# Re-timing the projection, output and x1 transpose slots of the fused attention and FFN layer, with some waits and issue orders adjusted

A Trainium2 kernel in raw Bass, reviewed for correctness before it was run.

## The reference

~~~python
import numpy as np
import jax
import jax.numpy as jnp
def _softmax(x, axis=-1):
    return jax.nn.softmax(x, axis=axis)
def _gelu(x):
    return jax.nn.gelu(x, approximate=True)
def _silu(x):
    return jax.nn.silu(x)
def _sigmoid(x):
    return jax.nn.sigmoid(x)
def _layernorm(x, axis=-1, eps=1e-05):
    m = jnp.mean(x, axis=axis, keepdims=True)
    v = jnp.var(x, axis=axis, keepdims=True)
    return (x - m) / jnp.sqrt(v + eps)
def _scatter_add(tgt, idx, src, axis=0):
    return tgt.at[idx].add(src)
def _segment_sum(src, seg, n):
    return jax.ops.segment_sum(src, seg, n)
kernel_name = 'mk_seq_postln_d1_jaxref_r4_8824c0'
def setup_inputs(seed: int=0):
    np.random.seed(seed)
    _w = jnp.asarray
    def _L0_attn_setup():
        import jax, jax.numpy as jnp
        import numpy as np
        D_MODEL = 256
        NUM_HEADS = 16
        HEAD_DIM = D_MODEL // NUM_HEADS
        EPS = 1e-08
        key = jax.random.key(seed)
        ks = jax.random.split(key, 6)
        B, T = (4, 512)
        s = 0.02
        return {'x': jax.random.normal(ks[0], (B, T, D_MODEL), dtype=jnp.float32), 'Wq': jax.random.normal(ks[1], (D_MODEL, D_MODEL), dtype=jnp.float32) * s, 'Wk': jax.random.normal(ks[2], (D_MODEL, D_MODEL), dtype=jnp.float32) * s, 'Wv': jax.random.normal(ks[3], (D_MODEL, D_MODEL), dtype=jnp.float32) * s, 'Wo': jax.random.normal(ks[4], (D_MODEL, D_MODEL), dtype=jnp.float32) * s, 'bo': jnp.zeros((D_MODEL,), dtype=jnp.float32)}
    _L0_attn_in = _L0_attn_setup()
    def _L0_ffn_setup():
        import jax, jax.numpy as jnp
        import numpy as np
        DIM = 256
        HIDDEN = 768
        SCALE = 1.0 / 127.0
        def _dequant(w_int, dtype):
            return w_int.astype(dtype) * jnp.asarray(SCALE, dtype)
        key = jax.random.key(seed)
        k_x, k_g, k_u, k_d = jax.random.split(key, 4)
        x = jax.random.normal(k_x, (4, 512, DIM), dtype=jnp.float32)
        w_gate = jax.random.randint(k_g, (HIDDEN, DIM), -127, 128, dtype=jnp.int32)
        w_up = jax.random.randint(k_u, (HIDDEN, DIM), -127, 128, dtype=jnp.int32)
        w_down = jax.random.randint(k_d, (DIM, HIDDEN), -127, 128, dtype=jnp.int32)
        return {'x': x, 'w_gate': w_gate, 'w_up': w_up, 'w_down': w_down}
    _L0_ffn_in = _L0_ffn_setup()
    _d = {'L0_attn_x': _L0_attn_in['x'], 'L0_attn_Wq': _L0_attn_in['Wq'], 'L0_attn_Wk': _L0_attn_in['Wk'], 'L0_attn_Wv': _L0_attn_in['Wv'], 'L0_attn_Wo': _L0_attn_in['Wo'], 'L0_attn_bo': _L0_attn_in['bo'], 'L0_ffn_w_gate': _L0_ffn_in['w_gate'], 'L0_ffn_w_up': _L0_ffn_in['w_up'], 'L0_ffn_w_down': _L0_ffn_in['w_down']}
    _x0 = _d['L0_attn_x']
    _d['L0_attn_x'] = jax.random.normal(jax.random.fold_in(jax.random.key(seed), 1), (8, 512, 256), dtype=_x0.dtype)
    del _x0
    return _d
def reference(L0_attn_x, L0_attn_Wq, L0_attn_Wk, L0_attn_Wv, L0_attn_Wo, L0_attn_bo, L0_ffn_w_gate, L0_ffn_w_up, L0_ffn_w_down):
    def _L0_attn_ref(x, Wq, Wk, Wv, Wo, bo):
        import jax, jax.numpy as jnp
        import numpy as np
        D_MODEL = 256
        NUM_HEADS = 16
        HEAD_DIM = D_MODEL // NUM_HEADS
        EPS = 1e-08
        B, T, _ = x.shape
        H, D = (NUM_HEADS, HEAD_DIM)
        scale = jnp.sqrt(jnp.asarray(D, dtype=x.dtype))
        q = (x @ Wq.T).reshape(B, T, H, D).transpose(0, 2, 1, 3)
        k = (x @ Wk.T).reshape(B, T, H, D).transpose(0, 2, 1, 3)
        v = (x @ Wv.T).reshape(B, T, H, D).transpose(0, 2, 1, 3)
        s = jnp.einsum('bhtd,bhsd->bhts', q, k) / scale
        m = jnp.max(s, axis=-1, keepdims=True)
        e = jnp.exp(s - m)
        num = jnp.einsum('bhts,bhsd->bhtd', e, v)
        den = jnp.sum(e, axis=-1, keepdims=True) + EPS
        out = (num / den).transpose(0, 2, 1, 3).reshape(B, T, H * D)
        return out @ Wo.T + bo
    def _L0_ffn_ref(x, w_gate, w_up, w_down):
        import jax, jax.numpy as jnp
        import numpy as np
        DIM = 256
        HIDDEN = 768
        SCALE = 1.0 / 127.0
        def _dequant(w_int, dtype):
            return w_int.astype(dtype) * jnp.asarray(SCALE, dtype)
        wg = _dequant(w_gate, x.dtype)
        wu = _dequant(w_up, x.dtype)
        wd = _dequant(w_down, x.dtype)
        gate = jnp.einsum('bsd,hd->bsh', x, wg)
        up = jnp.einsum('bsd,hd->bsh', x, wu)
        h = jax.nn.silu(gate) * up
        return jnp.einsum('bsh,dh->bsd', h, wd)
    x = L0_attn_x
    x = _layernorm(x + _L0_attn_ref(x, L0_attn_Wq, L0_attn_Wk, L0_attn_Wv, L0_attn_Wo, L0_attn_bo), axis=-1)
    x = _layernorm(x + _L0_ffn_ref(x, L0_ffn_w_gate, L0_ffn_w_up, L0_ffn_w_down), axis=-1)
    return x
_drawn_inputs = setup_inputs
def setup_inputs(seed=0):
    import zlib
    import numpy as np
    out = dict(_drawn_inputs(seed))
    spreads = {'L0_attn_bo': (0.0, 0.29)}
    factors = {'L0_attn_Wq': 8.0, 'L0_attn_Wk': 8.0, 'L0_attn_Wv': 8.0, 'L0_attn_Wo': 8.0}
    for name, (base, spread) in spreads.items():
        noise = np.random.default_rng([zlib.crc32(name.encode()), seed]).standard_normal(out[name].shape)
        drawn = base * np.exp(spread * noise) if base else spread * noise
        out[name] = jnp.asarray(drawn.astype(out[name].dtype))
    for name, factor in factors.items():
        out[name] = (out[name] * factor).astype(out[name].dtype)
    return out
~~~

## The kernel before

This version passed the check below.

~~~python
from contextlib import ExitStack
import concourse.bass as bass
from concourse import mybir
F32 = mybir.dt.float32
F32R = mybir.dt.float32r
BF16 = mybir.dt.bfloat16
I32 = mybir.dt.int32
ACT = mybir.ActivationFunctionType
ALU = mybir.AluOpType
AX = mybir.AxisListType
P = 128
NB, T, D = 8, 512, 256
H, DH = 16, 16
HID = 768
TT = T // P
CT = D // P
NH = HID // P
QUADS = H // 4
SLOTS = H * TT
Q_TERMS = (0, 0, 0, 1, 1, 2)
K_TERMS = (0, 1, 2, 0, 1, 0)
KQ = 16 * len(Q_TERMS)
KM = KQ + 3
RING = 2
EPS_DEN = 1e-8
EPS_LN = 1e-5
W_SCALE = 1.0 / 127.0
LEAD = 28
PVLAG = 3
MLAG = 6
S_XT = (0, 3)
S_QK = (5, 9, 20, 25)
S_QK2 = (7, 11, 21, 27)
S_V = (17, 19, 23, 24)
S_TURN = (1, 1, 4, 4)
S_BACK = (8, 8)
S_OUT = (12, 13, 15, 16)
S_X1T = (28, 28)
FREE = [_s for _s in range(31, SLOTS) if _s % 4 != 2]
S_UP = FREE[0:18]
S_DOWN = (FREE[18], FREE[18], FREE[19], FREE[19], FREE[20],
          FREE[21], FREE[21], FREE[22], FREE[22], FREE[23])
PR_AT = {("xt", 0): 0, ("xt", 1): 1}
for _s, _key in sorted([(S_QK2[m], ("qk", m)) for m in range(4)] + [(S_V[2 * k + 1], ("v", k)) for k in range(2)]):
    PR_AT[_key] = len(PR_AT)
RM_ORDER = []
for _s in range(SLOTS):
    RM_ORDER.append(("tile", _s))
    if _s % 16 == MLAG - 1:
        RM_ORDER.append(("turn", (_s // 16 - 1) % QUADS))
RM_AT = {key: n for n, key in enumerate(RM_ORDER)}
RM_PER = len(RM_ORDER)
def rm_at(nb, key):
    if nb == NB:
        return -1
    return RM_AT[key] - (nb > 0 or RM_AT[key] > MLAG)
def turn_at(b, nb, Q):
    if Q < QUADS - 1:
        return b, rm_at(nb, ("turn", Q))
    return b + 1, rm_at(nb + 1, ("turn", Q))
def project_slot(n, s):
    if n >= 0 or s < S_V[0]:
        return s
    return s - (SLOTS - LEAD + 1 - S_V[0]) if s > SLOTS - LEAD else -9
def rowmax_of(i, n, s):
    ahead, tile = divmod(s + LEAD, SLOTS)
    return i + ahead, n + ahead, tile
W_TASKS = 4 + 3 * 3
def layer_program(nc, x, wq, wk, wv, wo, bo, wg, wu, wd, out):
    with ExitStack() as ctx:
        def sb(name, shape, dt):
            return ctx.enter_context(nc.sbuf_tensor(name, shape, dt))
        def sem(name):
            return ctx.enter_context(nc.semaphore(name))
        ident = sb("ident", [P, P], F32)
        identb = sb("identb", [P, P], BF16)
        wqT, wkT, wvT, woT = (sb(n, [P, 2, CT, D], F32R) for n in ("wqT", "wkT", "wvT", "woT"))
        wgT = sb("wgT", [P, CT, HID], F32R)
        wuT = sb("wuT", [P, CT, HID], F32R)
        wdT = sb("wdT", [P, NH, D], F32R)
        bo_rows = sb("bo_rows", [P, D], F32)
        minus_half = sb("minus_half", [P, TT], F32)
        eps_ln = sb("eps_ln", [P, TT], F32)
        zeros = sb("zeros", [P, T], BF16)
        x_in = sb("x_in", [P, TT, D], F32)
        ones = sb("ones", [3, T], BF16)
        parts = sb("parts", [P, 4, 3, T], BF16)
        qs = [sb(f"qs{n}", [KM, H, T], BF16) for n in range(2)]
        ks = [sb(f"ks{n}", [KM, H, T], BF16) for n in range(2)]
        v1 = [sb(f"v1_{n}", [P, TT, H, 2 * DH], F32) for n in range(2)]
        negmax = sb("negmax", [P, 2, 4, TT], F32)
        mrest = sb("mrest", [P, 2, 16], F32)
        mparts = sb("mparts", [P, 2, 64], BF16)
        mrows = sb("mrows", [P, P], BF16)
        e = sb("e", [P, RING, 4, T], F32)
        oT = sb("oT", [P, QUADS, T], F32)
        den = sb("den", [P, 2, H], F32)
        rden = sb("rden", [P, 2, H], F32)
        att = sb("att", [P, TT, D], F32)
        res = sb("res", [P, TT, D], F32)
        stats = sb("stats", [P, 2, TT, 6], F32)
        mv = sb("mv", [P, 2, TT, 2], F32)
        veps = sb("veps", [P, 2, TT], F32)
        rstd = sb("rstd", [P, 2, TT], F32)
        x1h = sb("x1h", [P, CT, T], F32R)
        x1l = sb("x1l", [P, CT, T], F32R)
        xTh, xTl = x1h, x1l
        th = sb("th", [P, 2, T], F32)
        hf = sb("hf", [P, 2, T], F32)
        rest = hf
        hh = sb("hh", [P, NH, T], F32R)
        hl = sb("hl", [P, NH, T], F32R)
        attTh, attTl = hh[:, 0:CT, :], hl[:, 0:CT, :]
        w_stage = oT[:, :, :].rearrange("p q (a c) -> p q a c", a=2)
        i_stage = [e[:, :, :, :].rearrange("p r j t -> p (r j t)")[:, k * 1536:(k + 1) * 1536] for k in range(2)]
        i_stage.append(att[:, :, :].rearrange("p a c -> p (a c)"))
        rm_ps = ctx.enter_context(nc.psum_tensor("rm_ps", [P, 2, T], F32))
        sc_ps = ctx.enter_context(nc.psum_tensor("sc_ps", [P, 2, T], F32))
        pv_ps = ctx.enter_context(nc.psum_tensor("pv_ps", [P, T], F32))
        pr_ps = ctx.enter_context(nc.psum_tensor("pr_ps", [P, T], F32))
        fi_ps = ctx.enter_context(nc.psum_tensor("fi_ps", [P, 2, T], F32))
        w_in = [sem(f"w_in{n}") for n in range(2)]
        w_flt = sem("w_flt")
        ready = sem("ready")
        ready_d = sem("ready_d")
        w_done, wl_done = sem("w_done"), sem("wl_done")
        ones_in = sem("ones_in")
        x_landed = sem("x_landed")
        bo_landed = sem("bo_landed")
        pr_full = sem("pr_full")
        xth_done, xtl_done = sem("xth_done"), sem("xtl_done")
        p1_done, r_done, p2_done, p3_done = sem("p1_done"), sem("r_done"), sem("p2_done"), sem("p3_done")
        stacked = [sem(f"stacked{m}") for m in range(2)]
        v_done = sem("v_done")
        rm_full, rm_free = sem("rm_full"), sem("rm_free")
        m_step, m_split = sem("m_step"), sem("m_split")
        mrow_in = [sem(f"mrow_in{q}") for q in range(QUADS)]
        sc_full, exp_done = sem("sc_full"), sem("exp_done")
        pv_done, ot_done = sem("pv_done"), sem("ot_done")
        fi_full = [sem(f"fi_full{k}") for k in range(2)]
        norm_step, att_done = sem("norm_step"), sem("att_done")
        ath_done, atl_done = sem("ath_done"), sem("atl_done")
        res_landed, res_bo = sem("res_landed"), sem("res_bo")
        r1_done, r2_done = sem("r1_done"), sem("r2_done")
        st_done, mv_done = sem("st_done"), sem("mv_done")
        ve_done, rs_done = sem("ve_done"), sem("rs_done")
        x1_done, x1h_done, x1l_done = sem("x1_done"), sem("x1h_done"), sem("x1l_done")
        th_done, pg_done, hf_done, hh_done, hl_done = (
            sem("th_done"), sem("pg_done"), sem("hf_done"), sem("hh_done"), sem("hl_done"))
        y_done, stored = sem("y_done"), sem("stored")
        def fi_tasks(bank, b, k):
            return b * 12 + (W_TASKS + 1 - bank) // 2 + k // 2
        def w_halves(n, half, bank):
            w = (wqT, wkT, wvT, woT)[n][:, half]
            if n >= 2:
                return [(w, bank.rearrange("p (c o) -> p c o", c=CT))]
            return [(w[:, c, :].rearrange("p (m d h) -> p m h d", m=2, h=8),
                     bank[:, c * D:(c + 1) * D].rearrange("p (m h d) -> p m h d", m=2, h=8)) for c in range(CT)]
        def iterations(eng, body):
            def live(i):
                return 0 <= i + 1 < NB, 0 <= i < NB, 0 <= i - 1 < NB
            for i in range(-1, 2):
                body(i, i % 2, live(i), i)
            end = 2 + (NB - 4) // 2 * 2
            with eng.Fori(1, end // 2) as pair:
                body(2 * pair, 0, (True,) * 3, 2)
                body(2 * pair + 1, 1, (True,) * 3, 3)
            for i in range(end, NB + 1):
                body(i, i % 2, live(i), i)
        block = ctx.enter_context(nc.Block())
        @block.sync
        def _(sp):
            sp.dma_start(x_in[:, :, :], x[0].rearrange("(t p) c -> p t c", p=P)).then_inc(x_landed, 16)
            for k, w in enumerate((wq, wk, wv, wo)):
                sp.dma_start(w_stage[:, k], w.rearrange("(a p) c -> p a c", p=P)).then_inc(w_in[0], 16)
            for stage, w in zip(i_stage[:2], (wg, wu)):
                sp.dma_start(stage.bitcast(I32).rearrange("p (a c) -> p a c", c=D),
                             w.rearrange("(a p) c -> p a c", p=P)).then_inc(w_in[1], 16)
            for k in range(2):
                dst = i_stage[2][:, 0:HID] if k == 0 else res[:, :, :].rearrange("p a c -> p (a c)")[:, 0:HID]
                sp.dma_start(dst.bitcast(I32), wd[k * P:(k + 1) * P, :]).then_inc(w_in[1], 16)
            sp.dma_start(bo_rows[:, :], bo.rearrange("(a n) -> a n", a=1).broadcast_to([P, D])).then_inc(bo_landed, 16)
            sp.wait_ge(ready_d, 1)
            for n in range(2):
                sp.dma_start(ks[n][KQ:KM, :, :], ones[:, :].unsqueeze(1).broadcast_to([3, H, T])).then_inc(ones_in, 16)
            def stack(b, par, m):
                sp.wait_ge(p3_done, 4 * b + 2 * m + 2)
                for which, dst, terms in ((0, qs, Q_TERMS), (1, ks, K_TERMS)):
                    for n, part in enumerate(terms):
                        sp.dma_start(dst[par][16 * n:16 * n + 16, 8 * m:8 * m + 8, :], parts[:, 2 * m + which, part, :])\
                          .then_inc(stacked[m], 16)
            def mrow(b, nb, par, Q):
                tb, at = turn_at(b, nb, Q)
                sp.wait_ge(rm_free, RM_PER * tb + at + 1)
                sp.dma_start(qs[par][KQ:KM, 4 * Q:4 * Q + 4, :], mrows[64 * (Q % 2):64 * (Q % 2) + 48, :])\
                  .then_inc(mrow_in[Q], 16)
            def body(i, par, live, n):
                project, attend, finish = live
                if n + 2 < NB:
                    sp.wait_ge(pr_full, 8 * (i + 1) + CT)
                    sp.dma_start(x_in[:, :, :], x[i + 2].rearrange("(t p) c -> p t c", p=P)).then_inc(x_landed, 16)
                if n >= 2:
                    store(i - 2)
                if finish:
                    if n >= 2:
                        sp.wait_ge(stored, 16 * (i - 1))
                    else:
                        sp.wait_ge(w_done, W_TASKS)
                    sp.dma_start(res[:, :, :], x[i - 1].rearrange("(t p) c -> p t c", p=P)).then_inc(res_landed, 16)
                if attend:
                    mrow(i, n, par, 1)
                if project:
                    stack(i + 1, 1 - par, 0)
                if attend:
                    mrow(i, n, par, 2)
                if project:
                    stack(i + 1, 1 - par, 1)
                if attend:
                    mrow(i, n, par, 3)
                if project:
                    mrow(i + 1, n + 1, 1 - par, 0)
            def store(b):
                sp.wait_ge(y_done, b + 1)
                sp.dma_start(out[b].rearrange("(t p) c -> p t c", p=P), res[:, :, :]).then_inc(stored, 16)
            iterations(sp, body)
            store(NB - 1)
            sp.wait_ge(stored, 16 * NB)
        @block.gpsimd
        def _(pool):
            nc.gpsimd.memset(ident[:, :], 0.0).then_inc(ready, 1)
            pool.wait_ge(ready, 1)
            nc.gpsimd.affine_select(out=ident[:, :], in_=ident[:, :], compare_op=ALU.not_equal, fill=1.0,
                                    base=0, pattern=[[-1, P]], channel_multiplier=1).then_inc(ready, 1)
            nc.gpsimd.memset(minus_half[:, :], -0.5)
            nc.gpsimd.memset(eps_ln[:, :], EPS_LN)
            nc.gpsimd.memset(zeros[:, :], 0.0)
            nc.gpsimd.memset(mparts[:, :, :], 0.0).then_inc(ready, 1)
            for n in range(2):
                nc.gpsimd.memset(v1[n][:, :, :, DH:], 1.0).then_inc(ready, 1)
            pool.wait_ge(ready, 5)
            def split(b, m):
                pool.wait_ge(r_done, 4 * b + m + 1)
                nc.gpsimd.tensor_tensor(parts[:, m, 1, :], rest[:, m % 2, :], zeros[:, :], ALU.add).then_inc(p2_done, 1)
                pool.wait_ge(p2_done, 4 * b + m + 1)
                nc.gpsimd.tensor_tensor(parts[:, m, 2, :], rest[:, m % 2, :], parts[:, m, 1, :],
                                        ALU.subtract).then_inc(p3_done, 1)
            def max_parts(b, Q, n):
                k = Q % 2
                step = 3 * (QUADS * b + Q)
                m = negmax[:, k].rearrange("p j t -> p (j t)")
                pool.wait_ge(rm_free, RM_PER * b + rm_at(n, ("tile", 16 * Q + 15)) + 1)
                nc.gpsimd.tensor_tensor(mparts[:, k, 0:16], m, zeros[:, 0:16], ALU.add).then_inc(m_step, 1)
                pool.wait_ge(m_step, step + 1)
                nc.gpsimd.tensor_tensor(mrest[:, k, :], m, mparts[:, k, 0:16], ALU.subtract).then_inc(m_step, 1)
                pool.wait_ge(m_step, step + 2)
                nc.gpsimd.tensor_tensor(mparts[:, k, 16:32], mrest[:, k, :], zeros[:, 0:16], ALU.add).then_inc(m_step, 1)
                pool.wait_ge(m_step, step + 3)
                nc.gpsimd.tensor_tensor(mparts[:, k, 32:48], mrest[:, k, :], mparts[:, k, 16:32],
                                        ALU.subtract).then_inc(m_split, 1)
            def rsqrt(b, k):
                pool.wait_ge(mv_done, 2 * b + k + 1)
                nc.gpsimd.tensor_tensor(veps[:, k, :], mv[:, k, :, 1], eps_ln[:, :], ALU.add).then_inc(ve_done, 1)
                pool.wait_ge(ve_done, 2 * b + k + 1)
                nc.gpsimd.tensor_tensor(rstd[:, k, :], veps[:, k, :], minus_half[:, :], ALU.pow).then_inc(rs_done, 1)
            def body(i, par, live, n):
                project, attend, finish = live
                for s in range(SLOTS):
                    if n >= 2 and s == 3:
                        rsqrt(i - 2, 1)
                    if finish and s == 4:
                        if n == 1:
                            pool.wait_ge(bo_landed, 16)
                        pool.wait_ge(res_landed, 16 * i)
                        for t in range(TT):
                            last = nc.gpsimd.tensor_tensor(res[:, t, :], res[:, t, :], bo_rows[:, :], ALU.add)
                        last.then_inc(res_bo, 1)
                    if finish and s == S_OUT[3] + 3:
                        rsqrt(i - 1, 0)
                    ps = project_slot(n, s)
                    if project and ps - 3 in S_QK2:
                        split(i + 1, S_QK2.index(ps - 3))
                    b, nb, tile = rowmax_of(i, n, s)
                    if tile % 16 == 0:
                        if tile and 0 <= nb < NB:
                            max_parts(b, tile // 16 - 1, nb)
                        elif tile == 0 and 0 < nb <= NB:
                            max_parts(b - 1, QUADS - 1, nb - 1)
                    if finish and s - 4 in S_UP[2::3]:
                        k = S_UP[2::3].index(s - 4)
                        pool.wait_ge(hh_done, NH * (i - 1) + k + 1)
                        nc.gpsimd.tensor_tensor(hl[:, k, :], hf[:, k % 2, :], hh[:, k, :].bitcast(F32),
                                                ALU.subtract).then_inc(hl_done, 1)
            iterations(pool, body)
            rsqrt(NB - 1, 1)
        @block.scalar
        def _(act):
            def copy(dst, src):
                return nc.scalar.activation(dst, src, ACT.Copy)
            def weights(n0, n1):
                for n in range(n0, n1):
                    act.wait_ge(fi_full[n % 2], n // 2 + 1)
                    bank = fi_ps[:, n % 2, :]
                    if n < 4:
                        for dst, src in w_halves(n, 0, bank):
                            last = copy(dst, src)
                        last.then_inc(w_done, 1)
                        continue
                    if n < 10:
                        r = (n - 4) % 3
                        dst = (wgT if n < 7 else wuT)[:, :, 256 * r:256 * r + 256]
                        bank = bank.rearrange("p (c o) -> p c o", c=CT)
                    else:
                        dst = wdT[:, 2 * (n - 10):2 * (n - 10) + 2, :]
                        bank = bank.rearrange("p (a o) -> p a o", a=2)
                    copy(dst, bank).then_inc(w_done, 1)
            def body(i, par, live, n):
                project, attend, finish = live
                if n == -1:
                    weights(0, 4)
                for s in range(SLOTS):
                    if n == -1 and s == SLOTS - LEAD + 4:
                        weights(4, W_TASKS)
                    if attend:
                        j, kt, Q = s % 4, s // 4 % TT, s // 16
                        if j == 0 and (n > 0 or s // 4 >= RING):
                            act.wait_ge(pv_done, 16 * i + s // 4 - RING + 1)
                        act.wait_ge(sc_full, SLOTS * i + s + 1)
                        nc.scalar.activation(e[:, s // 4 % RING, j, :], sc_ps[:, s % 2, :], ACT.Exp, scale=0.25)\
                            .then_inc(exp_done, 1)
                        if s >= 16 + PVLAG and s % 16 == PVLAG:
                            ot_copy(i, s // 16 - 1, n)
                    ps = project_slot(n, s)
                    if project and ps - 1 in S_XT:
                        k = S_XT.index(ps - 1)
                        act.wait_ge(pr_full, 8 * (i + 1) + k + 1)
                        copy(xTh[:, k, :], pr_ps[:, :]).then_inc(xth_done, 1)
                    if project and ps - 1 in S_QK2:
                        m = S_QK2.index(ps - 1)
                        act.wait_ge(pr_full, 8 * (i + 1) + PR_AT["qk", m] + 1)
                        if n > -1:
                            act.wait_ge(stacked[m // 2], 192 * (i + 1))
                        copy(parts[:, m, 0, :], pr_ps[:, :]).then_inc(p1_done, 1)
                    if project and ps - 1 in S_V[1::2]:
                        k = S_V[1::2].index(ps - 1)
                        act.wait_ge(pr_full, 8 * (i + 1) + PR_AT["v", k] + 1)
                        copy(v1[1 - par][:, 2 * k:2 * k + 2, :, 0:DH],
                             pr_ps[:, :].rearrange("p (t h d) -> p t h d", t=2, h=H)).then_inc(v_done, 1)
                    if not finish:
                        continue
                    if s == S_BACK[0] + 1:
                        for k in range(CT):
                            act.wait_ge(fi_full[k], fi_tasks(k, i - 1, 4) + 1)
                            copy(attTh[:, k, :], fi_ps[:, k, :]).then_inc(ath_done, 1)
                    if s == S_X1T[0] + 1:
                        for k in range(CT):
                            act.wait_ge(fi_full[k], fi_tasks(k, i - 1, 8) + 1)
                            copy(x1h[:, k, :], fi_ps[:, k, :]).then_inc(x1h_done, 1)
                    if s - 1 in S_UP[1::3]:
                        k = S_UP[1::3].index(s - 1)
                        act.wait_ge(fi_full[0], fi_tasks(0, i - 1, 10 + 2 * k) + 1)
                        if k >= 2 or n > 1:
                            act.wait_ge(hf_done, NH * (i - 1) + k - 1)
                        nc.scalar.activation(th[:, k % 2, :], fi_ps[:, 0, :], ACT.Tanh, scale=0.5 * W_SCALE)\
                            .then_inc(th_done, 1)
                    if s - 3 in S_UP[2::3]:
                        k = S_UP[2::3].index(s - 3)
                        act.wait_ge(hf_done, NH * (i - 1) + k + 1)
                        copy(hh[:, k, :], hf[:, k % 2, :]).then_inc(hh_done, 1)
                if attend:
                    ot_copy(i, QUADS - 1, n)
            def ot_copy(i, Q, n):
                act.wait_ge(pv_done, 16 * i + 4 * Q + 4)
                if Q == 0 and n > 0:
                    act.wait_ge(att_done, TT * i)
                copy(oT[:, Q, :], pv_ps[:, :]).then_inc(ot_done, 1)
            iterations(act, body)
        @block.vector
        def _(dve):
            nc.vector.memset(ones[:, :], 1.0).then_inc(ready_d, 1)
            dve.wait_ge(ready, 2)
            nc.vector.tensor_copy(identb[:, :], ident[:, :]).then_inc(ready_d, 1)
            for n in range(4):
                dve.wait_ge(w_done, n + 1)
                for (low, src), (high, _) in zip(w_halves(n, 1, fi_ps[:, n % 2, :]), w_halves(n, 0, fi_ps[:, n % 2, :])):
                    last = nc.vector.tensor_tensor(low, src, high.bitcast(F32), ALU.subtract)
                last.then_inc(wl_done, 1)
            def low_half(bank, high, low, done):
                nc.vector.tensor_tensor(low, bank, high.bitcast(F32), ALU.subtract).then_inc(done, 1)
            def stats_of(b, k, src, t0):
                for t in (t0, t0 + 1):
                    last = nc.vector.bn_stats(stats[:, k, t, :], src[:, t, :])
                last.then_inc(st_done, 1)
            def mean_var(b, k):
                for t in range(TT):
                    last = nc.vector.bn_aggr(mv[:, k, t, :], stats[:, k, t, :])
                last.then_inc(mv_done, 1)
            def normalise(b, k, buf, done):
                dve.wait_ge(rs_done, 2 * b + k + 1)
                for t in range(TT):
                    last = nc.vector.tensor_scalar(buf[:, t, :], buf[:, t, :], mv[:, k, t, 0:1], rstd[:, k, t:t + 1],
                                                   ALU.subtract, ALU.mult)
                last.then_inc(done, 1)
            def rowmax(b, nb, tile):
                j, t, Q = tile // TT % 4, tile % TT, tile // 16
                if nb < NB:
                    at = rm_at(nb, ("tile", tile))
                    dve.wait_ge(rm_full, RM_PER * b + at + 1)
                    if tile % 16 == 0 and (Q >= 2 or nb > 0):
                        dve.wait_ge(m_split, QUADS * b + Q - 1)
                    nc.vector.tensor_reduce(negmax[:, Q % 2, j, t:t + 1], rm_ps[:, at % 2, :], AX.X, ALU.max,
                                            negate=True).then_inc(rm_free, 1)
                if tile % 16 == MLAG - 1:
                    if Q:
                        m_out(b, nb, Q - 1)
                    elif nb:
                        m_out(b - 1, nb - 1, QUADS - 1)
            def m_out(b, nb, Q):
                tb, at = turn_at(b, nb, Q)
                dve.wait_ge(rm_full, RM_PER * tb + at + 1)
                if Q >= 2 or nb > 0:
                    dve.wait_ge(mrow_in[(Q + 2) % 4], 16 * b + (16 if Q >= 2 else 0))
                r = 64 * (Q % 2)
                nc.vector.tensor_copy(mrows[r:r + 48, :], rm_ps[:, at % 2, :].bitcast(BF16)[r:r + 48, 0:P])\
                    .then_inc(rm_free, 1)
            def body(i, par, live, n):
                project, attend, finish = live
                b = i - 1
                for s in range(SLOTS):
                    if n == -1 and s == SLOTS - LEAD + 2:
                        dve.wait_ge(w_in[1], 64)
                        for stage in (i_stage[0], i_stage[1], i_stage[2][:, 0:HID],
                                      res[:, :, :].rearrange("p a c -> p (a c)")[:, 0:HID]):
                            nc.vector.tensor_copy(stage, stage.bitcast(I32)).then_inc(w_flt, 1)
                    if finish and s == S_OUT[3] + 3:
                        dve.wait_ge(st_done, 4 * b + 2)
                    if n >= 2 and s == 2:
                        dve.wait_ge(st_done, 4 * (i - 2) + 4)
                    rb, nb, tile = rowmax_of(i, n, s)
                    if 0 <= nb < NB or (nb == NB and tile == MLAG - 1):
                        rowmax(rb, nb, tile)
                    if n >= 2:
                        norm2(i - 2, s)
                    if finish and s == S_OUT[3] + 3:
                        mean_var(b, 0)
                    ps = project_slot(n, s)
                    if project and ps - 1 in S_XT:
                        k = S_XT.index(ps - 1)
                        dve.wait_ge(xth_done, CT * (i + 1) + k + 1)
                        low_half(pr_ps[:, :], xTh[:, k, :], xTl[:, k, :], xtl_done)
                    if project and ps - 2 in S_QK2:
                        m = S_QK2.index(ps - 2)
                        dve.wait_ge(p1_done, 4 * (i + 1) + m + 1)
                        if m >= 2 or n > -1:
                            dve.wait_ge(p3_done, 4 * (i + 1) + m - 1)
                        nc.vector.tensor_tensor(rest[:, m % 2, :], pr_ps[:, :], parts[:, m, 0, :],
                                                ALU.subtract).then_inc(r_done, 1)
                    if not finish:
                        continue
                    for t in range(TT):
                        if s - 1 - t % 2 == S_TURN[t]:
                            attention(b, t, n)
                    if s == S_BACK[0] + 2:
                        for k in range(CT):
                            dve.wait_ge(ath_done, CT * b + k + 1)
                            low_half(fi_ps[:, k, :], attTh[:, k, :], attTl[:, k, :], atl_done)
                    if s - 1 in S_OUT[1::2]:
                        k = S_OUT[1::2].index(s - 1)
                        dve.wait_ge(fi_full[k], fi_tasks(k, b, 6) + 1)
                        if k == 0:
                            dve.wait_ge(res_bo, b + 1)
                        half = res[:, 2 * k:2 * k + 2, :].rearrange("p a c -> p (a c)")
                        nc.vector.tensor_tensor(half, fi_ps[:, k, :], half, ALU.add).then_inc(r1_done, 1)
                    if s - 2 in S_OUT[1::2]:
                        k = S_OUT[1::2].index(s - 2)
                        dve.wait_ge(r1_done, 2 * b + k + 1)
                        stats_of(b, 0, res, 2 * k)
                    if s == S_OUT[3] + 6:
                        normalise(b, 0, res, x1_done)
                    if s == S_X1T[0] + 2:
                        for k in range(CT):
                            dve.wait_ge(x1h_done, CT * b + k + 1)
                            low_half(fi_ps[:, k, :], x1h[:, k, :], x1l[:, k, :], x1l_done)
                    if s - 2 in S_UP[1::3]:
                        k = S_UP[1::3].index(s - 2)
                        dve.wait_ge(th_done, NH * b + k + 1)
                        nc.vector.scalar_tensor_tensor(th[:, k % 2, :], th[:, k % 2, :], 1.0, fi_ps[:, 0, :],
                                                       ALU.add, ALU.mult).then_inc(pg_done, 1)
                    if s - 2 in S_UP[2::3]:
                        k = S_UP[2::3].index(s - 2)
                        dve.wait_ge(fi_full[1], fi_tasks(1, b, 11 + 2 * k) + 1)
                        dve.wait_ge(pg_done, NH * b + k + 1)
                        if k == 0 and project:
                            dve.wait_ge(p3_done, 4 * (i + 1) + 4)
                        if k >= 2 or n > 1:
                            dve.wait_ge(hl_done, NH * b + k - 1)
                        nc.vector.tensor_tensor(hf[:, k % 2, :], fi_ps[:, 1, :], th[:, k % 2, :],
                                                ALU.mult).then_inc(hf_done, 1)
                if finish:
                    for k in range(2):
                        down(i, b, k, n)
            def norm2(b, s):
                if s in (0, 1):
                    dve.wait_ge(r2_done, 2 * b + s + 1)
                    stats_of(b, 1, res, 2 * s)
                if s == 2:
                    mean_var(b, 1)
                if s == 5:
                    normalise(b, 1, res, y_done)
            def attention(b, t, n):
                bank = fi_ps[:, t % 2, :].rearrange("p (h c) -> p h c", c=2 * DH)
                dve.wait_ge(fi_full[t % 2], fi_tasks(t % 2, b, t) + 1)
                nc.vector.tensor_scalar(den[:, t % 2, :], bank[:, :, DH], EPS_DEN, None, ALU.add)\
                    .then_inc(norm_step, 1)
                dve.wait_ge(norm_step, 8 * b + 2 * t + 1)
                nc.vector.reciprocal(rden[:, t % 2, :], den[:, t % 2, :]).then_inc(norm_step, 1)
                dve.wait_ge(norm_step, 8 * b + 2 * t + 2)
                nc.vector.tensor_tensor(att[:, t, :].rearrange("p (h d) -> p h d", d=DH), bank[:, :, 0:DH],
                                        rden[:, t % 2, :].unsqueeze(2).broadcast_to([P, H, DH]),
                                        ALU.mult).then_inc(att_done, 1)
            def down(i, b, k, n):
                dve.wait_ge(fi_full[k], fi_tasks(k, b, 22) + 1)
                nc.vector.scalar_tensor_tensor(
                    res[:, 2 * k:2 * k + 2, :].rearrange("p a c -> p (a c)"), fi_ps[:, k, :], 0.5 * W_SCALE ** 3,
                    res[:, 2 * k:2 * k + 2, :].rearrange("p a c -> p (a c)"), ALU.mult, ALU.add).then_inc(r2_done, 1)
            iterations(dve, body)
            for s in range(6):
                if s == 2:
                    dve.wait_ge(st_done, 4 * NB)
                norm2(NB - 1, s)
        @block.tensor
        def _(pe):
            mm = nc.tensor.matmul
            def weights(n0, n1):
                for n in range(n0, n1):
                    if n >= 2:
                        pe.wait_ge(w_done, n - 1)
                        pe.wait_ge(wl_done, min(n - 1, 4))
                    bank = fi_ps[:, n % 2, :]
                    for c in range(4):
                        if n < 4:
                            src = w_stage[:, n, c % 2, (c // 2) * P:(c // 2 + 1) * P]
                        elif n < 10:
                            r = (n - 4) % 3
                            src = i_stage[(n - 4) // 3].rearrange("p (a c) -> p a c", c=D)[
                                :, 2 * r + c % 2, (c // 2) * P:(c // 2 + 1) * P]
                        else:
                            half = (i_stage[2], res[:, :, :].rearrange("p a c -> p (a c)"))[c % 2]
                            hid = 2 * (n - 10) + c // 2
                            src = half[:, hid * P:(hid + 1) * P]
                        last = nc.tensor.transpose(bank[:, c * P:(c + 1) * P], src, ident[:, :])
                    last.then_inc(fi_full[n % 2], 1)
            def halves(out_, left, right, which):
                steps = [(a, b_, c) for a, b_ in ((1, 0), (0, 1), (0, 0)) for c in range(CT)]
                for k in which:
                    a, b_, c = steps[k]
                    last = mm(out_, left(a, c), right(b_, c), start=(k == 0), stop=(k == 5))
                return last
            def rowmax(b, nb, tile, par):
                j, t, Q = tile // TT % 4, tile % TT, tile // 16
                if nb < NB:
                    at = rm_at(nb, ("tile", tile))
                    if tile % 32 == 0:
                        pe.wait_ge(stacked[tile // 32], 192 * (b + 1))
                    if nb > 0 or at >= 2:
                        pe.wait_ge(rm_free, RM_PER * b + at - 1)
                    h = 4 * Q + j
                    mm(rm_ps[:, at % 2, :], qs[par][0:KQ, h, t * P:(t + 1) * P], ks[par][0:KQ, h, :],
                       start=True, stop=True).then_inc(rm_full, 1)
                if tile % 16 == MLAG - 1:
                    if Q:
                        m_turn(b, nb, Q - 1)
                    elif nb:
                        m_turn(b - 1, nb - 1, QUADS - 1)
            def m_turn(b, nb, Q):
                tb, at = turn_at(b, nb, Q)
                pe.wait_ge(m_split, QUADS * b + Q + 1)
                pe.wait_ge(rm_free, RM_PER * tb + at - 1)
                if nb == 0 and Q == 0:
                    pe.wait_ge(ready_d, 2)
                nc.tensor.transpose(rm_ps[:, at % 2, :].bitcast(BF16)[:, 0:P],
                                    mparts[:, :, :].rearrange("p a m -> p (a m)"), identb[:, :]).then_inc(rm_full, 1)
            def body(i, par, live, n):
                project, attend, finish = live
                b = i - 1
                if n == -1:
                    pe.wait_ge(ready, 2)
                    pe.wait_ge(w_in[0], 64)
                    weights(0, 4)
                    pe.wait_ge(wl_done, 4)
                for s in range(SLOTS):
                    if n == -1 and s == SLOTS - LEAD + 4:
                        pe.wait_ge(w_flt, 4)
                        weights(4, W_TASKS)
                    rb, nb, tile = rowmax_of(i, n, s)
                    if 0 <= nb < NB or (nb == NB and tile == MLAG - 1):
                        rowmax(rb, nb, tile, par if nb == n else 1 - par)
                    if attend:
                        j, kt, Q = s % 4, s // 4 % TT, s // 16
                        h = 4 * Q + j
                        if n == 0 and s == 0:
                            pe.wait_ge(ready, 5)
                            pe.wait_ge(ones_in, 32)
                        if s % 16 == 0:
                            pe.wait_ge(mrow_in[Q], 16 * (i + 1))
                        if n > 0 or s >= 2:
                            pe.wait_ge(exp_done, SLOTS * i + s - 1)
                        mm(sc_ps[:, s % 2, :], ks[par][0:KM, h, kt * P:(kt + 1) * P], qs[par][0:KM, h, :],
                           start=True, stop=True).then_inc(sc_full, 1)
                        if s >= 3 + PVLAG and (s - 3 - PVLAG) % 4 == 0:
                            product(i, par, (s - 3 - PVLAG) // 4, n)
                    ps = project_slot(n, s)
                    if project and ps in S_XT:
                        k = S_XT.index(ps)
                        if k == 0:
                            pe.wait_ge(x_landed, 16 * (i + 2))
                            if n > -1:
                                pe.wait_ge(r_done, 4 * (i + 1))
                        else:
                            pe.wait_ge(xtl_done, CT * (i + 1) + k)
                        for t in range(TT):
                            last = nc.tensor.transpose(pr_ps[:, t * P:(t + 1) * P], x_in[:, t, k * P:(k + 1) * P],
                                                       ident[:, :])
                        last.then_inc(pr_full, 1)
                    if project and (ps in S_QK or ps in S_QK2):
                        first = ps in S_QK
                        m = (S_QK if first else S_QK2).index(ps)
                        if first:
                            pr_free(i, ("qk", m))
                        w = (wqT, wkT)[m % 2]
                        last = halves(pr_ps[:, :], lambda a, c: w[:, a, c, (m // 2) * P:(m // 2 + 1) * P],
                                      lambda a, c: (xTh, xTl)[a][:, c, :], range(0, 3) if first else range(3, 6))
                        if not first:
                            last.then_inc(pr_full, 1)
                    if project and ps in S_V:
                        t = S_V.index(ps)
                        if t % 2 == 0:
                            pr_free(i, ("v", t // 2))
                        last = halves(pr_ps[:, (t % 2) * D:(t % 2 + 1) * D],
                                      lambda a, c: (xTh, xTl)[a][:, c, t * P:(t + 1) * P],
                                      lambda a, c: wvT[:, a, c, :], range(6))
                        if t % 2:
                            last.then_inc(pr_full, 1)
                    if not finish:
                        continue
                    for t in range(TT):
                        if s == S_TURN[t]:
                            if t == 0:
                                pe.wait_ge(ot_done, QUADS * i)
                            if t >= 2:
                                pe.wait_ge(att_done, TT * b + t - 1)
                            elif n > 1:
                                pe.wait_ge(r2_done, 2 * (b - 1) + t + 1)
                            elif t == 0:
                                pe.wait_ge(w_done, W_TASKS)
                            for Q in range(QUADS):
                                last = nc.tensor.transpose(fi_ps[:, t % 2, Q * P:(Q + 1) * P],
                                                           oT[:, Q, t * P:(t + 1) * P], ident[:, :])
                            last.then_inc(fi_full[t % 2], 1)
                    for c in range(CT):
                        if s == S_BACK[c]:
                            pe.wait_ge(att_done, TT * b + TT)
                            for t in range(TT):
                                last = nc.tensor.transpose(fi_ps[:, c, t * P:(t + 1) * P], att[:, t, c * P:(c + 1) * P],
                                                           ident[:, :])
                            last.then_inc(fi_full[c], 1)
                    if s in S_OUT:
                        t = S_OUT.index(s)
                        if t == 0:
                            pe.wait_ge(atl_done, CT * b + CT)
                        last = halves(fi_ps[:, t // 2, (t % 2) * D:(t % 2 + 1) * D],
                                      lambda a, c: (attTh, attTl)[a][:, c, t * P:(t + 1) * P],
                                      lambda a, c: woT[:, a, c, :], range(6))
                        if t % 2:
                            last.then_inc(fi_full[t // 2], 1)
                    for c in range(CT):
                        if s == S_X1T[c]:
                            pe.wait_ge(x1_done, b + 1)
                            for t in range(TT):
                                last = nc.tensor.transpose(fi_ps[:, c, t * P:(t + 1) * P], res[:, t, c * P:(c + 1) * P],
                                                           ident[:, :])
                            last.then_inc(fi_full[c], 1)
                    if s in S_UP:
                        k, third = divmod(S_UP.index(s), 3)
                        for q in ((0, 1, 2), (3, 4, 5), (6, 7))[third]:
                            bank, a, c = q // 4, 1 - q // 2 % 2, q % 2
                            if q % 4 == 0:
                                if k == 0:
                                    pe.wait_ge(x1l_done, CT * b + CT)
                                else:
                                    pe.wait_ge((pg_done, hf_done)[bank], NH * b + k)
                            last = mm(fi_ps[:, bank, :], (wgT, wuT)[bank][:, c, k * P:(k + 1) * P],
                                      (x1h, x1l)[a][:, c, :], start=(q % 4 == 0), stop=(q % 4 == 3))
                            if q % 4 == 3:
                                last.then_inc(fi_full[bank], 1)
                    for q in range(len(S_DOWN)):
                        if s == S_DOWN[q]:
                            down(i, q // 5, q % 5)
                if finish:
                    down(i, 0, NH - 1)
                if attend:
                    product(i, par, 15, n)
                if finish:
                    down(i, 1, NH - 1)
            def pr_free(i, key):
                before = {at: k for k, at in PR_AT.items()}[PR_AT[key] - 1]
                if before[0] == "xt":
                    pe.wait_ge(xtl_done, CT * (i + 1) + CT)
                elif before[0] == "qk":
                    pe.wait_ge(r_done, 4 * (i + 1) + before[1] + 1)
                else:
                    pe.wait_ge(v_done, 2 * (i + 1) + before[1] + 1)
            def down(i, k, g):
                b = i - 1
                if g == 0:
                    pe.wait_ge((pg_done, hf_done)[k], NH * b + NH)
                if k == 0:
                    pe.wait_ge(hl_done, NH * b + g + 1)
                for t in (2 * k, 2 * k + 1):
                    for part in (hl, hh):
                        last = mm(fi_ps[:, k, (t % 2) * D:(t % 2 + 1) * D], part[:, g, t * P:(t + 1) * P],
                                  wdT[:, g, :], start=(g == 0 and t % 2 == 0 and part is hl),
                                  stop=(g == NH - 1 and t % 2 == 1 and part is hh), skip_group_check=True)
                if g == NH - 1:
                    last.then_inc(fi_full[k], 1)
            def product(i, par, g, n):
                Q, kt = g // TT, g % TT
                if g == 0:
                    pe.wait_ge(v_done, 2 * (i + 1))
                if kt == 0 and (Q or n > 0):
                    pe.wait_ge(ot_done, QUADS * i + Q)
                pe.wait_ge(exp_done, SLOTS * i + 4 * g + 4)
                for j in range(4):
                    last = mm(pv_ps[32 * j:32 * j + 32, :], v1[par][:, kt, 4 * Q + j, :], e[:, g % RING, j, :],
                              start=(kt == 0), stop=(kt == TT - 1), tile_position=(0, 32 * j))
                last.then_inc(pv_done, 1)
            iterations(pe, body)
_INS = ["L0_attn_x", "L0_attn_Wq", "L0_attn_Wk", "L0_attn_Wv", "L0_attn_Wo", "L0_attn_bo",
        "L0_ffn_w_gate", "L0_ffn_w_up", "L0_ffn_w_down"]
def kernel(**inputs):
    import numpy as _np
    import concourse.bacc as _bacc
    from concourse import mybir as _mybir
    from concourse.bass_utils import run_bass_kernel_spmd as _run
    nc = _bacc.Bacc("TRN2", target_bir_lowering=False, num_devices=1)
    arrays, args = {}, []
    for name in _INS:
        a = _np.ascontiguousarray(inputs[name])
        arrays[f"in_{name}_dram"] = a
        args.append(nc.dram_tensor(f"in_{name}_dram", a.shape, _mybir.dt.from_np(a.dtype), kind="ExternalInput").ap())
    out = nc.dram_tensor("out_0_dram", (NB, T, D), _mybir.dt.float32, kind="ExternalOutput").ap()
    layer_program(nc, *args, out)
    r = _run(nc, [arrays], core_ids=[0])
    return r.results[0]["out_0_dram"]
~~~

## The change

The change spreads the projection, output and transpose work over different slots so that TensorE, ScalarE and VectorE stall less on one another. ScalarE drains the projection bank before the slot's exponential, and VectorE takes the remainder in the same slot, so that `pr_ps` is freed sooner. The bias add on GpSimd moves later. The up projection multiplies the high half of x1 first, so that it can start as soon as `x1h` is ready while VectorE still computes `x1l`.

~~~diff
--- before.py
+++ after.py
@@ -28,15 +28,15 @@
 LEAD = 28
 PVLAG = 3
 MLAG = 6
 S_XT = (0, 3)
-S_QK = (5, 9, 20, 25)
-S_QK2 = (7, 11, 21, 27)
-S_V = (17, 19, 23, 24)
+S_QK = (5, 9, 17, 27)
+S_QK2 = (7, 11, 21, 28)
+S_V = (13, 15, 23, 24)
 S_TURN = (1, 1, 4, 4)
 S_BACK = (8, 8)
-S_OUT = (12, 13, 15, 16)
-S_X1T = (28, 28)
+S_OUT = (12, 16, 19, 20)
+S_X1T = (29, 29)
 FREE = [_s for _s in range(31, SLOTS) if _s % 4 != 2]
 S_UP = FREE[0:18]
 S_DOWN = (FREE[18], FREE[18], FREE[19], FREE[19], FREE[20],
           FREE[21], FREE[21], FREE[22], FREE[22], FREE[23])
@@ -266,9 +266,9 @@
                 project, attend, finish = live
                 for s in range(SLOTS):
                     if n >= 2 and s == 3:
                         rsqrt(i - 2, 1)
-                    if finish and s == 4:
+                    if finish and s == 11:
                         if n == 1:
                             pool.wait_ge(bo_landed, 16)
                         pool.wait_ge(res_landed, 16 * i)
                         for t in range(TT):
@@ -319,17 +319,8 @@
                     weights(0, 4)
                 for s in range(SLOTS):
                     if n == -1 and s == SLOTS - LEAD + 4:
                         weights(4, W_TASKS)
-                    if attend:
-                        j, kt, Q = s % 4, s // 4 % TT, s // 16
-                        if j == 0 and (n > 0 or s // 4 >= RING):
-                            act.wait_ge(pv_done, 16 * i + s // 4 - RING + 1)
-                        act.wait_ge(sc_full, SLOTS * i + s + 1)
-                        nc.scalar.activation(e[:, s // 4 % RING, j, :], sc_ps[:, s % 2, :], ACT.Exp, scale=0.25)\
-                            .then_inc(exp_done, 1)
-                        if s >= 16 + PVLAG and s % 16 == PVLAG:
-                            ot_copy(i, s // 16 - 1, n)
                     ps = project_slot(n, s)
                     if project and ps - 1 in S_XT:
                         k = S_XT.index(ps - 1)
                         act.wait_ge(pr_full, 8 * (i + 1) + k + 1)
@@ -344,8 +335,17 @@
                         k = S_V[1::2].index(ps - 1)
                         act.wait_ge(pr_full, 8 * (i + 1) + PR_AT["v", k] + 1)
                         copy(v1[1 - par][:, 2 * k:2 * k + 2, :, 0:DH],
                              pr_ps[:, :].rearrange("p (t h d) -> p t h d", t=2, h=H)).then_inc(v_done, 1)
+                    if attend:
+                        j, kt, Q = s % 4, s // 4 % TT, s // 16
+                        if j == 0 and (n > 0 or s // 4 >= RING):
+                            act.wait_ge(pv_done, 16 * i + s // 4 - RING + 1)
+                        act.wait_ge(sc_full, SLOTS * i + s + 1)
+                        nc.scalar.activation(e[:, s // 4 % RING, j, :], sc_ps[:, s % 2, :], ACT.Exp, scale=0.25)\
+                            .then_inc(exp_done, 1)
+                        if s >= 16 + PVLAG and s % 16 == PVLAG:
+                            ot_copy(i, s // 16 - 1, n)
                     if not finish:
                         continue
                     if s == S_BACK[0] + 1:
                         for k in range(CT):
@@ -446,10 +446,10 @@
                     if project and ps - 1 in S_XT:
                         k = S_XT.index(ps - 1)
                         dve.wait_ge(xth_done, CT * (i + 1) + k + 1)
                         low_half(pr_ps[:, :], xTh[:, k, :], xTl[:, k, :], xtl_done)
-                    if project and ps - 2 in S_QK2:
-                        m = S_QK2.index(ps - 2)
+                    if project and ps - 1 in S_QK2:
+                        m = S_QK2.index(ps - 1)
                         dve.wait_ge(p1_done, 4 * (i + 1) + m + 1)
                         if m >= 2 or n > -1:
                             dve.wait_ge(p3_done, 4 * (i + 1) + m - 1)
                         nc.vector.tensor_tensor(rest[:, m % 2, :], pr_ps[:, :], parts[:, m, 0, :],
@@ -681,13 +681,13 @@
                             last.then_inc(fi_full[c], 1)
                     if s in S_UP:
                         k, third = divmod(S_UP.index(s), 3)
                         for q in ((0, 1, 2), (3, 4, 5), (6, 7))[third]:
-                            bank, a, c = q // 4, 1 - q // 2 % 2, q % 2
+                            bank, a, c = q // 4, q // 2 % 2, q % 2
+                            if k == 0 and bank == 0:
+                                pe.wait_ge((x1h_done, x1l_done)[a], CT * b + c + 1)
                             if q % 4 == 0:
-                                if k == 0:
-                                    pe.wait_ge(x1l_done, CT * b + CT)
-                                else:
+                                if k:
                                     pe.wait_ge((pg_done, hf_done)[bank], NH * b + k)
                             last = mm(fi_ps[:, bank, :], (wgT, wuT)[bank][:, c, k * P:(k + 1) * P],
                                       (x1h, x1l)[a][:, c, :], start=(q % 4 == 0), stop=(q % 4 == 3))
                             if q % 4 == 3:
~~~

## The check

The check is the build for the chip, then a run in the instruction-level simulator with its race detector on. The run must end, and the outputs must be finite and agree with the reference within bounds. The ways it can end:

A. it passes
B. a data race: two accesses to the same memory (SBUF, PSUM or DRAM) that nothing orders, a PSUM bank conflict among them
C. a semaphore race: a wait that different increments can meet, or an increment or clear that is not ordered with a wait and can change what the wait sees
D. deadlock or hang: instructions wait on each other for ever, whether the build finds the cycle, the simulator stops, or the run times out
E. NaN or inf turns up in an output or on the way
F. wrong values: finite, but they differ from the reference by more than the check allows
G. a read of memory that was never written or still holds another tile's data, or an access out of bounds
H. the build refuses the kernel: no space, an operand or instruction that the hardware rules do not allow, or a check of the builder such as low-precision accumulation
I. the chip stops the program with an error

## The review, before the run

**Up projection and `fi_ps` bank 0 (least trusted).**
- At `S_X1T` = 29, TensorE transposes x1 into `fi_ps[:, 0, :]` and `fi_ps[:, 1, :]`. ScalarE copies them to `x1h` at slot 30.
- VectorE, at slot `S_X1T[0] + 2` = 31, runs `low_half(fi_ps[:, k, :], x1h[:, k, :], x1l[:, k, :], x1l_done)`. Bank 0 therefore has two readers, ScalarE and then VectorE.
- TensorE starts the up projection at `S_UP[0]` = 31. For k=0, q=0 the new indices give bank 0, a=0, c=0. The matmul has `start=True` and writes all of `fi_ps[:, 0, :]`.
- Before the change, `x1l_done >= CT*b + CT` stood ahead of this write. That wait covered the `x1l` operand and also the release of both banks.
- Now the wait is `(x1h_done, x1l_done)[a]` with a=0, so `x1h_done >= 2b+1`. VectorE's `low_half` for k=0 waits for exactly the same value. One ScalarE increment releases both the reader and the overwriter.
- q=1 waits only for `x1h_done >= 2b+2` and writes bank 0 again. The first `x1l_done` wait comes at q=2, after two writes.

No other edge closes this gap. TensorE's slot-31 rowmax wait on `rm_free` reaches back only to VectorE's reduction about two tiles earlier. The `exp_done` wait concerns ScalarE. VectorE also does its slot-31 rowmax before `low_half`, so the overwrite probably comes first.

The first trip is n=1, b=0: `x1h_done` = 1 releases both sides. This is an unordered TensorE write against a VectorE read of the same bytes. The Trainium skill's PSUM page says that such an access to one bank and quadrant is not arbitrated by the hardware. Without a detector, `x1l` would become gate partial sums minus `x1h`, giving wrong values.

Bank 1 is safe: q=4 follows q=3's `x1l_done >= 2b+2`. For k>0, bank 0 is covered by `pg_done`.

**`pr_ps` order.** `PR_AT` stays xt0, xt1, qk0, qk1, v0, qk2, v1, qk3. The spans 5–7, 9–11, 13–15, 17–21, 23–24 and 27–28 do not overlap. Each `pr_free` names the preceding reader. Safe.

**Prologue n=-1.** `S_V[0]` = 13 makes slots 0–12 direct and maps s=37..63 to 13..39.
- The VectorE remainder for m=1 falls at slot 12, thanks to `ps - 1`.
- GpSimd's split m=1 moves to s=38, but nothing in GpSimd blocks before it. The s=36 rowmax still gets `stacked[0]`.
- Weight tasks at s=40 precede the v copy on ScalarE. v0 is issued on TensorE at s=39. No cycle.

**ScalarE reorder.** A copy at slot s needs TensorE's slot s-1 project work, which needs exponentials only up to s-3. No cycle.

**VectorE remainder one slot earlier.** It still waits for `p1_done`, so the bank's two readers stay ordered. `rest` is guarded by `p3_done`, and its alias `hf` by `p3_done >= 4(i+1)+4`.

**x1h/xTh alias.** The last projection matmul is at 28 and the transposes are at 29. `fi_full` comes after both. Safe.

**Output path.**
- `S_OUT` = (12, 16, 19, 20) gives r1 at 17 and 21, stats at 18 and 22, mean and rsqrt at 23, normalise at 26 and x1T at 29.
- The bias add at GpSimd slot 11 still precedes r1 through `res_bo`.
- The task order in each `fi_ps` bank is unchanged, so the `fi_tasks` counts hold.

**Semaphore counts.** `x1h_done` and `x1l_done` each have one in-order producer with two increments per batch, so the intermediate waits are exact.

**Numerics, shapes and dtypes.** Adding the high half first only reorders fp32 accumulation. `start` and `stop` stay at q%4 = 0 and 3. No operand shapes or dtypes change.

Chances: A 3%, B 92%, C 1%, D 1%, E 0.5%, F 2%, G 0.3%, H 0.1%, I 0.1%.

Forecast: B.

## The result

The version failed with a data race.

~~~text
PsumBankConflict: PSUM bank conflict (core 0): DVE READ(fi_ps) and the earlier PE WRITE(fi_ps) both use PSUM bank 6, partitions 0-31, and nothing orders them: the earlier instruction is PE instruction #596 and engine DVE is only synchronized with PE instructions through #594. Two engines may not access one 2048-byte PSUM bank within the same 32-partition quadrant at the same time, reads included and whether or not their bytes overlap (here partitions 0-127 on PE and 0-127 on DVE): the bank is one single-ported RAM per partition and the hardware does not arbitrate. On trn2 the NEFF runs to completion and NRT reports TRAINIUM_NC_ERROR_TYPE_PSUM_COLLISION (NRT_EXEC_COMPLETED_WITH_ERR, code 1004), a colliding read can return corrupted data and a colliding Activation or DVE write is mostly dropped; measured for every pairing of a PE write, an Activation read or write and a DVE read or write in one block, clean across quadrants and across banks. Order the two with a semaphore wait, or put them on different banks. (neuron-cc's scheduler fences such pairs, in a pass concourse does not run; Tile serializes the accesses to each PSUM bank.)
Prior Instruction I-5826 :  PE Matmult wait:S[x1h_done]>=1 out=[dt.float32@fi_ps_set:[[1024, 128], [1, 512]]] in=[dt.float32r@x1h_set:[[1024, 128], [1, 512]], dt.float32r@wgT_set:[[1536, 128], [1, 128]]] start_tensor_calc=True stop_tensor_calc=False tile_size=(128, 128) tile_position=(0, 0) 
Current Instruction I-3158 : DVE TensorTensor wait:S[x1h_done]>=1 out=[dt.float32r@x1l_set:[[1024, 128], [1, 512]]] in=[dt.float32@fi_ps_set:[[1024, 128], [1, 512]], dt.float32@x1h_set:[[1024, 128], [1, 512]]] op=AluOpType.subtract  update:S[x1l_done]++1
~~~

## The repair

A later version passed the same check. Against the failing version:

~~~diff
--- before.py
+++ after.py
@@ -683,11 +683,11 @@
                         k, third = divmod(S_UP.index(s), 3)
                         for q in ((0, 1, 2), (3, 4, 5), (6, 7))[third]:
                             bank, a, c = q // 4, q // 2 % 2, q % 2
-                            if k == 0 and bank == 0:
-                                pe.wait_ge((x1h_done, x1l_done)[a], CT * b + c + 1)
                             if q % 4 == 0:
                                 if k:
                                     pe.wait_ge((pg_done, hf_done)[bank], NH * b + k)
+                                elif bank == 0:
+                                    pe.wait_ge(x1l_done, CT * b + CT)
                             last = mm(fi_ps[:, bank, :], (wgT, wuT)[bank][:, c, k * P:(k + 1) * P],
                                       (x1h, x1l)[a][:, c, :], start=(q % 4 == 0), stop=(q % 4 == 3))
                             if q % 4 == 3:
~~~

## Which parts matter

Each of these was run through the same check:

- only the part of the repair at lines 686 to 687 (from `if k == 0 and bank == 0:`) of the failing version: failed with a data race ("PsumBankConflict: PSUM bank conflict (core 0): Activation READ(fi_ps) and the earlier PE WRITE(fi_ps) both use PSUM bank 6, partitions 0-31, and nothing orders them: the earlier instruction is PE instruction #598 and engine Activation is only synchronized with PE instructions through #589. Two engines may not access one 2048-byte PSUM bank within the same 32-partition quadrant at the same time, reads included and whether or not their bytes overlap (here partitions 0-127 on PE and 0-127 on Activation): the bank is one single-ported RAM per partition and t")
- only the part of the repair at lines 691 to 691 (from `last = mm(fi_ps[:, bank, :], (wgT, wuT)[bank][:, c, k * P:(k + 1) * P]`) of the failing version: passed the check

## Why

**The fault.** The up projection's first wait did two jobs, and the change kept only one. Before, at k = 0, TensorE waited on `pe.wait_ge(x1l_done, CT * b + CT)` ahead of the `start=True` matmul. That wait said that `x1l` existed as an operand. It also said that VectorE had finished reading both halves of `fi_ps`, from which `x1l` is computed. The new wait is `pe.wait_ge((x1h_done, x1l_done)[a], CT * b + c + 1)`. It follows the operand of each matmul and no longer the readers of the bank being written.

**The bank.** Counting the PSUM tensors in order of allocation, `rm_ps` takes banks 0–1, `sc_ps` 2–3, `pv_ps` 4, `pr_ps` 5 and `fi_ps` 6–7. Bank 6 is therefore `fi_ps[:, 0, :]`.

**The order of events.**
- The x1 transposes fill the bank at slot 29, and ScalarE copies it to `x1h` at slot 30.
- At slot 31 VectorE runs `low_half(fi_ps[:, k, :], x1h[:, k, :], x1l[:, k, :], x1l_done)`. For k = 0 it waits for `x1h_done` ≥ `CT*b + 1`.
- Also at slot 31, TensorE reaches k = 0, q = 0, with bank 0, a = 0, c = 0. It waits for the same `x1h_done` ≥ `CT*b + 1` and writes the whole bank.
- For b = 0 both waits are `x1h_done` ≥ 1, exactly as the two instructions in the message show. One increment releases the reader and the overwriter together.

The instruction numbers agree if each matmul counts as one. At slot 31 TensorE issues the row-max matmul, the score matmul and then q = 0. If q = 0 is #596, the row-max matmul is #594. VectorE waits for that matmul through `rm_full` in the same slot, which matches "only synchronized with PE instructions through #594".

q = 1 is exposed in the same way, since it waits only for `x1h_done` ≥ `CT*b + 2`. q = 2 is the first to wait on `x1l_done`.

**The repair.** The added branch `elif bank == 0:` with `pe.wait_ge(x1l_done, CT * b + CT)` removes the fault. `x1l_done` rises when a `low_half` completes, and each `low_half` starts only after ScalarE's copy of that half. Both increments together therefore cover both readers of both banks, and both operands. The insertion alone passed the check, with the per-matmul waits still in place.

Deleting lines 686–687 alone does not help. It leaves k = 0 with no wait, and the check then reports ScalarE's read of the same bank against PE #598. By the same count, #598 is q = 2, and #589 is the slot-30 score matmul that ScalarE waits for through `sc_full`. The read is then the slot-30 copy into `x1h`. With the insertion in place the old waits are merely redundant, so their removal is tidying.

This is a cure: the write now comes after the reads on every trip. It costs the early start of the up projection. The high-half-first order of the matmuls survives, but the first one again waits for the last `x1l`.

**Not involved.** The new slots, the moved bias add, ScalarE's reordering, VectorE's earlier remainder and the index `q // 2 % 2` all stand in the passing versions.

**Not settled.** The evidence does not show what values the failing version would have produced, or whether the early start could be kept by other means.

## On a chip

It can go wrong there, depending on timing: the Trainium skill's PSUM page says that TensorE writing and VectorE reading one bank and quadrant at once raises a collision error (status 1004), and that colliding reads mostly return wrong data. By the code, if the writes of q = 0 and q = 1 land fully before the read there is no collision between them, but `x1l[:, 0, :]` is then computed from gate partial sums instead of x1.

## The review in hindsight

The review forecast B and named the lines, the bank and the trip that the message shows. The deciding step was to ask what the removed `x1l_done` wait had protected besides its operand: "That wait covered the `x1l` operand and also the release of both banks."

It then put the two waits side by side: "One ScalarE increment releases both the reader and the overwriter." Both instructions in the message carry that same wait.

It also looked for another edge and closed that route, since the row-max wait on `rm_free` reaches back too far to cover `low_half`. Its clearance of the slot moves, the ScalarE reorder and the earlier remainder agrees with the run that added only the missing wait and passed.

## What to carry to other kernels

When a wait is weakened so that an instruction starts as soon as its inputs are ready, list what else the old wait ordered, above all the readers of the memory that the instruction overwrites. If the new wait has the same semaphore and value as the wait of a remaining reader, one increment releases both and those two waits do not order them. For a PSUM bank drained by two engines in turn, check that the next write is ordered after both reads have completed.
